# A change to a kernel

A Trainium2 kernel in raw Bass. Each change is traced through the code before it is run; then its result is given, and at the end why.

## The inputs

From the reference program:

~~~python
kernel_name = 'mk_sandwich_d1_jaxref_r8_9dc564'
~~~

The reference program's inputs, by name, type and shape:

~~~text
L0_attn_x: float32 [8, 256, 128]
L0_attn_W_qkv: float32 [128, 384]
L0_attn_b_qkv: float32 [384]
L0_attn_W_out: float32 [128, 128]
L0_attn_b_out: float32 [128]
L0_attn_rel_bias: float32 [257, 16]
L0_ffn_w1_w: float32 [512, 128]
L0_ffn_w1_s: float32 [512]
L0_ffn_w2_w: float32 [512, 128]
L0_ffn_w2_s: float32 [512]
L0_ffn_h1_w: float32 [512, 512]
L0_ffn_h1_s: float32 [512]
L0_ffn_h2_w: float32 [512, 512]
L0_ffn_h2_s: float32 [512]
L0_ffn_w3_w: float32 [128, 512]
L0_ffn_w3_s: float32 [128]
~~~

## The kernel

This version passes the check below. Parts that the changes do not touch are left out, as marked.

~~~python
import concourse.bass as bass
from concourse import mybir
from contextlib import ExitStack
F32 = mybir.dt.float32
F32R = mybir.dt.float32r
I32 = mybir.dt.int32
AX = mybir.AxisListType
ALU = mybir.AluOpType
ACT = mybir.ActivationFunctionType
B, S, D = 8, 256, 128
H, DK = 16, 8
HID = 512
P = 128
EPS = 1e-5
TOK = B * S
NT = TOK // P
TPB = S // P
MAX_REL = 128
REL = 2 * MAX_REL + 1
WIN = P + S
EXT = WIN + P - 1
CH = 512
NCH = TOK // CH
TPC = CH // P
BPC = CH // S
NK = HID // P
PAIRS = H // 2
GROUPS = H // 4
# ... lines 29 to 33 left out
RANGES = 2
RPAIRS = PAIRS // RANGES
W1, W2, W_H1, W_H2, W3 = 0, HID, 2 * HID, 2 * HID + NK * HID, 2 * HID + 2 * NK * HID
WCOLS = W3 + NK * D
WPIECE = 512
SLOTS = 4
G_SLOT, A1_SLOT, A2_SLOT = (0, 1, 2, 1), (3, 0, 0, 3), (1, 3, 2, 1)
G_HALF, A1_HALF, A2_HALF = (0, 1, 0, 1), (1, 0, 0, 1), (1, 0, 0, 1)
UNITS = ((0, 2), (2, 2), (4, 4), (8, 4), (12, 4))
# ... lines 43 to 52 stand in the diff
    return bass.AP(tensor=ap.tensor, offset=ap.offset + 2 * s * WIN,
                   ap=[list(ap.ap[0]), [WIN, 2], [P, 2], [1, S]])
def reverse(ap):
# ... lines 56 to 60 left out
def build(nc, x, wq, wk, wv, bqk, brows, bv, wo, bo, ext, w1, s1, w2, s2, h1, h1s, h2, h2s, w3, w3s,
          ident_in, out):
    ctx = ExitStack()
    with ctx:
        def sb(name, shape, dt=F32):
            return ctx.enter_context(nc.sbuf_tensor(name, shape, dt))
        def sem(name):
            return ctx.enter_context(nc.semaphore(name))
        ident = sb("ident", [P, P])
        identr = sb("identr", [P, P], F32R)
        wq_sb = sb("wq_sb", [P, D])
        wk_sb = sb("wk_sb", [P, D])
        wv_sb = sb("wv_sb", [P, D])
        wo_sb = sb("wo_sb", [P, D])
# ... lines 75 to 78 left out
        bv_bc = sb("bv_bc", [P, D])
        bo_bc = sb("bo_bc", [P, D])
        xs = sb("xs", [P, NT, D])
# ... lines 82 to 86 left out
        xn = sb("xn", [P, TPC, D])
# ... lines 88 to 93 left out
        def unit_of_parts(a, u):
            first, tiles = UNITS[u]
            at = first % TPC * P
            return qk_parts[first // TPC][:, a, :, at:at + tiles * P]
        qk_hi = [unit_of_parts(0, u) for u in range(NU)]
        qk_lo = [unit_of_parts(1, u) for u in range(NU)]
        row_w = w_lo[:, 0:2 * PAIRS * P].rearrange("p (a s n) -> p a s n", a=2, s=PAIRS)
# ... lines 101 to 110 stand in the diff
        ffn_parts = room[:, 0:2 * NK * CH * SLOTS].rearrange("p (q a k n) -> p q a k n", a=2, q=SLOTS, k=NK)
# ... lines 112 to 119 stand in the diff
        xT_of = (ring[:, 0:S], ring[:, S:2 * S], ring[:, 4 * S:4 * S + CH], xT[:, :], xT[:, :])
        oT = sb("oT", [P, 2, GROUPS, S])
        rsum = sb("rsum", [P, H])
        on = sb("on", [P, TPB, D])
# ... lines 124 to 130 stand in the diff
        w3s_sb = sb("w3s_sb", [P, 1])
        act_f = ring[:, 0:2 * NK * CH].rearrange("p (a k n) -> p a k n", a=2, k=NK)
        gate = raw[:, :, :].rearrange("p h c -> p (h c)")[:, 0:2 * CH].rearrange("p (a n) -> p a n", a=2)
        y3T = y_and_z[:, 0:CH]
        w_low_all_0 = xn[:, :, :].rearrange("p t d -> p (t d)")
        x_norm = (xn[:, 0:2, :], xn[:, 2:4, :], y_and_z[:, :].rearrange("p (t d) -> p t d", t=TPC), xn, xn)
        place = [ctx.enter_context(nc.psum_tensor(f"place{i}", [P, 2, 2 * S], F32)) for i in range(3)]
        pv = ctx.enter_context(nc.psum_tensor("pv", [P, 512], F32))
        misc = ctx.enter_context(nc.psum_tensor("misc", [P, 512], F32))
        bank = [place[0][:, 0, :], place[0][:, 1, :], place[1][:, 0, :], place[1][:, 1, :],
                place[2][:, 0, :], place[2][:, 1, :], pv[:, :], misc[:, :]]
# ... lines 142 to 162 left out
        raw_in = [sem(f"raw_in{s}") for s in range(PAIRS)]
        scales_in = sem("scales_in")
        ffn_w_in = [sem(f"ffn_w_in{i}") for i in range(5)]
        const_set = sem("const_set")
# ... lines 167 to 169 left out
        ones_set = sem("ones_set")
# ... lines 171 to 182 left out
        table_lo_set = sem("table_lo_set")
# ... lines 184 to 188 left out
        xT_set = sem("xT_set")
# ... lines 190 to 195 left out
        parts_out = [sem(f"parts_out{u}") for u in range(NU)]
        second_rows_in = sem("second_rows_in")
        rows_in = [[sem(f"rows_in{r}{p}") for p in range(2)] for r in range(RANGES)]
        mrow_in = [sem(f"mrow_in{r}") for r in range(RANGES)]
# ... lines 200 to 202 left out
        mrow_set = sem("mrow_set")
# ... lines 204 to 214 left out
        y_read = sem("y_read")
# ... lines 216 to 218 left out
        zT_ready = sem("zT_ready")
        z_hi_set = sem("z_hi_set")
        z_lo_set = sem("z_lo_set")
# ... lines 222 to 225 left out
        w_low_top_set = sem("w_low_top_set")
        w_low_row = sem("w_low_row")
# ... lines 228 to 256 left out
        LAST = NCH - 1
        ZERO_DMAS = 2
        MROW_DMAS = 2
        PARTS_OUT = 4 * 16
# ... lines 261 to 267 left out
        SPLIT_AT = ((), (0,), (1,), (2, 3), (4, 5, 6), (7, 8, 9), (10,), ())
        def wait_gate_low(eng, c, k):
# ... lines 270 to 277 stand in the diff
        def wait_max_place(eng, i):
            if 2 <= i < PAIRS:
                eng.wait_ge(ms_read, i - 1)
            elif i == PAIRS:
                eng.wait_ge(ms_read, PAIRS)
            elif i > PAIRS:
                eng.wait_ge(exp_done, i - PAIRS)
        def wait_score_place(eng, i):
            if i == 0:
                eng.wait_ge(rows_set, 2 * PAIRS)
            elif i == 1:
                eng.wait_ge(ms_read, PAIRS - 1)
            elif i + SHARED < B * PAIRS:
# ... lines 291 to 300 left out
        def load_table(eng, s):
            eng.dma_start(raw[:, 2 * s:2 * s + 2, :],
                          bass.AP(tensor=ext.tensor, offset=2 * s * EXT,
                                  ap=[[1, P], [EXT, 2], [1, WIN]])).then_inc(raw_in[s], 16)
        def send_mrow(eng, b, r):
            eng.wait_ge(mrow_set, b * RANGES + r + 1)
# ... lines 307 to 311 left out
        def _(sp):
            xv = x.rearrange("(t p) d -> p t d", p=P)
            def load_x(u):
                first, tiles = UNITS[u]
                sp.dma_start(xs[:, first:first + tiles, :], xv[:, first:first + tiles, :]).then_inc(x_in[u], 16)
            load_x(0)
            sp.dma_start(ident[:, :], ident_in).then_inc(ident_loaded, 16)
# ... lines 319 to 323 left out
            sp.wait_ge(ones_set, 2)
            for half in range(2):
                to = 64 * half + KROWS
                for rows, src in ((q_rows, zeros), (k_rows, ones)):
# ... lines 328 to 333 left out
            def store_twice(dram, first, step, src, done):
                plane, row = dram.ap[0][0], dram.ap[1][0]
                at = src.ap[0][0]
                sp.dma_start(bass.AP(tensor=dram.tensor, offset=dram.offset + first * plane,
# ... lines 338 to 340 left out
            def store_parts(u):
                first, tiles = UNITS[u]
                tok = slice(first * P, (first + tiles) * P)
                for i, dram in enumerate((q_dram, k_dram)):
                    sp.wait_ge(qk_hi_set, (u - 1) * 2 + i + 1)
                    hi = qk_hi[u][:, i, :].bitcast(F32)
                    if i == 0:
                        sp.dma_start(dram[0, :, tok], hi).then_inc(parts_out[u], 16)
                    else:
                        store_twice(dram[:, :, tok], 0, 2, hi, parts_out[u])
                    sp.wait_ge(qk_lo_set, (u - 1) * 2 + i + 1)
                    sp.dma_start(dram[1, :, tok], qk_lo[u][:, i, :].bitcast(F32)).then_inc(parts_out[u], 16)
            def row_dmas(b, first, pairs, done):
                for half in range(2):
                    for rows, dram, second in ((q_rows, q_dram, 0), (k_rows, k_dram, 1)):
                        for n in range(2):
                            to = 64 * half + n * 2 * DK
                            src = bass.AP(tensor=dram.tensor,
                                          offset=n * second * P * TOK + (half * HALF + first) * TOK + b * S,
                                          ap=[[H * TOK, 2 * DK], [TOK, pairs], [1, S]])
                            sp.dma_start(rows[to:to + 2 * DK, b % 2, first:first + pairs, :].bitcast(F32),
                                         src).then_inc(done, 16)
            def load_rows(b, r):
                if b % BPC == 0 and r == 0:
                    sp.wait_ge(parts_out[UNIT_OF[b]], PARTS_OUT)
                for half in range(2):
                    to = 64 * half + KROWS
                    sp.dma_start(q_rows[to:to + 1, b % 2, r * RPAIRS:(r + 1) * RPAIRS, :].bitcast(F32),
                                 zeros[0:RPAIRS, :].bitcast(F32)).then_inc(rows_in[r][b % 2], 16)
                row_dmas(b, r * RPAIRS, RPAIRS, rows_in[r][b % 2])
            store_parts(1)
            sp.wait_ge(parts_out[1], PARTS_OUT)
# ... lines 373 to 377 left out
            for b in range(B):
# ... lines 379 to 389 left out
                if b == 0:
                    for dst, src in ((wo_sb[:, :], wo), (bo_bc[:, :], bo.broadcast_to((P, D)))):
# ... lines 392 to 401 left out
            for c in range(NCH + 1):
                first, tiles = (c * TPC, TPC) if c < LAST else (LAST * TPC + (c - LAST) * TPB, TPB)
                sp.wait_ge(out_set, c + 1)
                sp.dma_start(ov[:, first:first + tiles, :], xs[:, first:first + tiles, :]).then_inc(out_done, 16)
            sp.wait_ge(out_done, (NCH + 1) * 16)
# ... lines 407 to 414 stand in the diff
            def inv_std(n, width, at=0):
                pool.wait_ge(var_set, n)
# ... lines 417 to 420 left out
            def table_high(s):
                pool.wait_ge(raw_in[s], 16)
                nc.gpsimd.tensor_copy(table_hi[:, 2 * s:2 * s + 2, :],
# ... lines 424 to 433 left out
                table_high(s)
            x_inv_std(3)
# ... lines 436 to 446 stand in the diff
                if piece * WPIECE < 4 * CH:
                    pool.wait_ge(parts_out[3], PARTS_OUT)
                elif piece * WPIECE < 8 * CH:
                    pool.wait_ge(parts_out[4], PARTS_OUT)
# ... lines 451 to 465 left out
                is_0 = xT[:, :] if last else w_hi[:, WCOLS - WPIECE:WCOLS]
                nc.gpsimd.tensor_scalar(is_0, w_lo[:, cols], 0.0, None, ALU.is_equal).then_inc(w_low_is_0_set, 1)
# ... lines 468 to 473 stand in the diff
                    inv_std((b - 1) * 2 + NU + 2, TPB)
                    pool.wait_ge(z_set, b)
# ... lines 476 to 488 left out
            inv_std((B - 1) * 2 + NU + 1, TPB)
            inv_std((B - 1) * 2 + NU + 2, TPB)
# ... lines 491 to 493 left out
            for half in range(2):
                inv_std(LAST + half + NU + 2 * B + 1, TPB, LAST * TPC + half * TPB)
        @block.vector
        def _(dve):
            nc.vector.memset(blank[:, :].bitcast(F32), 0.0).then_inc(blank_set, 1)
# ... lines 499 to 509 left out
            def normalize(dst, src, t, at=0):
                return nc.vector.tensor_scalar(dst, src, mv[:, at + t, 0:1], rstd[:, at + t:at + t + 1],
                                               ALU.subtract, ALU.mult)
            def x_moments(u):
                first, tiles = UNITS[u]
                dve.wait_ge(x_in[u], 16)
                moments(lambda t: xs[:, first + t, :], tiles, u * 2, first)
            def x_normalize(u):
                first, tiles = UNITS[u]
# ... lines 519 to 521 left out
                for t in range(tiles):
                    last = normalize(x_norm[u][:, t, :], xs[:, first + t, :], t, first)
# ... lines 524 to 532 left out
            def keep_v(u):
                first, tiles = UNITS[u]
# ... lines 535 to 559 left out
            nc.vector.tensor_scalar(minus_ident[:, :], ident[:, :], -1.0, None, ALU.mult).then_inc(minus_set, 1)
# ... lines 561 to 563 left out
            nc.vector.tensor_copy(identr[:, :], ident[:, :]).then_inc(identr_set, 1)
# ... lines 565 to 567 left out
            def maxima(b, s):
                dve.wait_ge(ms_ready, b * PAIRS + s + 1)
                nc.vector.tensor_reduce(
                    mx[:, s // RPAIRS, :, :, s % RPAIRS].rearrange("p i k -> p k i"),
                    max_tile(b * PAIRS + s)[:, :, :].rearrange("p k (i n) -> p k i n", i=TPB),
                    AX.X, ALU.max, negate=True).then_inc(ms_read, 1)
            def write_bias(i):
                wait_score_place(dve, i)
                nc.vector.tensor_copy(score_tile(i)[:, :, :].rearrange("p k (j n) -> p k j n", j=2),
                                      pair_windows(raw[:, :, :], i % PAIRS)).then_inc(bias_set_dve, 1)
            base = POST_MOMENTS
            def weigh(b, it):
                dve.wait_ge(o_ready, b * TPB + it + 1)
                heads = misc[:, :].rearrange("p (h c) -> p h c", h=H)
                n = b * 6 + base + 1 + it
                nc.vector.reciprocal(rsum[:, :], heads[:, :, DK]).then_inc(dve_order, 1)
                dve.wait_ge(dve_order, n)
                nc.vector.tensor_tensor(
                    on[:, it, :].rearrange("p (h d) -> p h d", h=H), heads[:, :, 0:DK],
                    rsum[:, :].rearrange("p (h o) -> p h o", o=1).broadcast_to((P, H, DK)),
                    ALU.mult).then_inc(on_set, 1)
            def attn_moments(b):
                dve.wait_ge(y_ready, b + 1)
                if b == 0:
                    dve.wait_ge(out_w_in, 32)
                nc.vector.tensor_tensor(y[:, :, :], misc[:, 0:TPB * D].rearrange("p (t d) -> p t d", t=TPB),
                                        bo_bc[:, :].rearrange("p (o d) -> p o d", o=1).broadcast_to((P, TPB, D)),
                                        ALU.add).then_inc(y_read, 1)
                dve.wait_ge(y_read, b + 1)
                moments(lambda t: y[:, t, :], TPB, b * 6 + base + 2)
            def residual(b):
                dve.wait_ge(rstd_set, b * 2 + NU + 1)
                for t in range(TPB):
                    last = normalize(y[:, t, :], y[:, t, :], t)
                last.then_inc(y_norm, 1)
                dve.wait_ge(y_norm, b + 1)
                xb = xs[:, TPB * b:TPB * b + TPB, :]
                nc.vector.tensor_tensor(xb, xb, y[:, :, :], ALU.add).then_inc(x1_set, 1)
                dve.wait_ge(x1_set, b + 1)
# ... lines 607 to 616 stand in the diff
                tok = slice(b * S, (b + 1) * S)
                nc.vector.tensor_tensor(z_parts[:, 1, tok], misc[:, 0:S], z_parts[:, 0, tok].bitcast(F32),
                                        ALU.subtract).then_inc(z_lo_set, 1)
            for s in range(PAIRS):
                maxima(0, s)
# ... lines 622 to 634 left out
            def largest_low():
                dve.wait_ge(w_low_all_0_set, WPIECES + 1)
                nc.vector.tensor_reduce(w_low_top[:, :], w_low_all_0, AX.X, ALU.min).then_inc(w_low_top_set, 1)
                dve.wait_ge(w_low_top_set, 1)
                nc.vector.tensor_scalar(w_low_top[:, :], w_low_top[:, :], 0.0, None,
                                        ALU.is_equal).then_inc(w_low_top_set, 1)
# ... lines 641 to 655 stand in the diff
                            q_and_k_low(3, s - 2)
                        if s == 4:
# ... lines 658 to 660 left out
                        if s == 7:
                            x_normalize(4)
# ... lines 663 to 674 stand in the diff
                            second_norm(b - 1)
                            if b in (2, 3):
# ... lines 677 to 684 stand in the diff
                for k in tiles:
                    dve.wait_ge((a1_hi_set, a2_hi_set)[i], c * NK + (k + 1))
# ... lines 687 to 690 left out
            def gate_product(c, k):
# ... lines 692 to 694 left out
                elif c == 3:
# ... lines 696 to 711 left out
            z_low(B - 2)
# ... lines 713 to 715 left out
            weigh(B - 1, 0)
# ... lines 717 to 720 left out
            weigh(B - 1, 1)
# ... lines 722 to 727 left out
            attn_moments(B - 1)
            layer_low(1, 0, (1,))
            residual(B - 1)
            layer_low(1, 0, (2, 3))
            second_norm(B - 1)
            layer_low(0, 1)
            layer_low(1, 1, (0, 1))
            z_low(B - 1)
# ... lines 736 to 757 left out
            def end_norm(half):
# ... lines 759 to 765 left out
                first = LAST * TPC + at
                xc = xs[:, first:first + TPB, :]
                nc.vector.tensor_tensor(xc, xc, xn[:, at:at + TPB, :], ALU.add).then_inc(out_set, 1)
# ... lines 769 to 784 left out
        def _(act):
# ... lines 786 to 789 left out
            act.dma_start(bv_bc[:, :], bv.broadcast_to((P, D))).then_inc(bv_in, 16)
            act.wait_ge(const_set, 1)
            nc.scalar.activation(table_loaded[:, :], mhalf[:, 0:1], ACT.Exp)
            def keep_xT(u):
# ... lines 794 to 796 left out
                nc.scalar.copy(xT_of[u], bank[TBANK[u]][:, T_AT[u]:T_AT[u] + UNITS[u][1] * P]).then_inc(xT_set, 1)
# ... lines 798 to 813 left out
            def keep_rows(s):
                act.wait_ge(row_less, s + 1)
                for i, rows in enumerate((q_rows, k_rows)):
# ... lines 817 to 836 left out
            def minus_max(b, r):
                act.wait_ge(mT_ready, b * RANGES + r + 1)
                if b > 0:
                    act.wait_ge(mrow_in[r], b * MROW_DMAS * 16)
                nc.scalar.copy(mrow[:, r, :], misc[0:2 * RPAIRS, 0:S]).then_inc(mrow_set, 1)
            keep_xT(2)
            take(PAIRS - 2)
            minus_max(0, 0)
# ... lines 845 to 849 left out
            def probabilities(b, s):
                act.wait_ge(st_ready, b * PAIRS + (s + 1))
                if not (b == 0 and s < PRING):
                    act.wait_ge(pv_ready, b * GROUPS + ((s - PRING) // 2 + 1))
                nc.scalar.activation(probs[:, s % PRING, :, :, :].rearrange("p k j n -> p (k j n)"),
                                     score_tile(b * PAIRS + s)[:, :, :].rearrange("p k n -> p (k n)"),
                                     ACT.Exp).then_inc(exp_done, 1)
            def write_bias(i):
                wait_score_place(act, i)
                nc.scalar.copy(score_tile(i)[:, :, :].rearrange("p k (j n) -> p k j n", j=2),
                               pair_windows(raw[:, :, :], i % PAIRS)).then_inc(bias_set, 1)
            def keep_weighted(b, g):
                act.wait_ge(pv_ready, b * GROUPS + (g + 1))
                nc.scalar.copy(oT[:, b % 2, g, :], reverse(pv[:, 0:S])).then_inc(oT_set, 1)
            def keep_onT(b):
                act.wait_ge(onT_ready, b + 1)
                nc.scalar.copy(onT[:, :], misc[:, 0:S]).then_inc(onT_set, 1)
            def keep_zT(b):
# ... lines 868 to 877 stand in the diff
                        if b > 0:
                            keep_weighted(b - 1, GROUPS - 1)
                        minus_max(b, 1)
                    if b == 0:
                        if s == 1:
                            keep_xT(3)
                        if s in (2, 3):
# ... lines 885 to 904 stand in the diff
            def gate_silu(c, k):
                n = c * NK + k
# ... lines 907 to 914 left out
            def layer(c, i, outputs=range(NK)):
# ... lines 916 to 918 left out
                for k in outputs:
# ... lines 920 to 922 left out
                    elif i == 0:
# ... lines 924 to 933 left out
            def keep_y3(c, first=False):
                act.wait_ge(y3_back, c + 1)
                if not first:
# ... lines 937 to 944 left out
            for n in range(3 * NK):
                if n == NK:
                    keep_zT(B - 2)
# ... lines 948 to 952 left out
            keep_onT(B - 1)
# ... lines 954 to 957 left out
            keep_zT(B - 1)
# ... lines 959 to 982 left out
        def _(pe):
            mm = nc.tensor.matmul
            def stream(o, weights, columns, count):
                for _ in range(count):
                    mm(o[:, 0:2 * P], weights[:, :], windows(columns[:, :], 0, 0, 2, P), start=True, stop=True,
                       skip_group_check=True)
# ... lines 989 to 1008 left out
            stream(bank[5], blank, blank, 3)
            def row_products(s):
                if s > 1:
                    pe.wait_ge(rows_set, 2 * (s - 1))
                for i in range(2):
                    pe.wait_ge(row_w_set[i], 2)
                    last = mm(bank[s % 2][:, i * S:(i + 1) * S], row_w[:, i, s, :], xT_of[0], start=(i == 0), stop=False,
                              skip_group_check=True)
                last.then_inc(row_ready, 1)
            def row_lows(s):
                pe.wait_ge(taken_set, 2 * s + 2)
                mm(bank[s % 2].rearrange("p (a n) -> p a n", a=2), minus_ident[:, :], taken[s % 2], start=False,
                   stop=True, skip_group_check=True).then_inc(row_less, 1)
            pe.wait_ge(xT_set, 1)
# ... lines 1023 to 1027 left out
            pe.wait_ge(xT_set, 2)
# ... lines 1029 to 1035 left out
            def max_scores(b, s):
                if s % RPAIRS == 0:
                    if b == 1:
                        pe.wait_ge(extra_in, 4 * 16)
                        pe.wait_ge(second_rows_in, SECOND_DMAS * 16)
                    else:
                        pe.wait_ge(rows_in[s // RPAIRS][b % 2], b // 2 * (ROW_DMAS + ZERO_DMAS) * 16)
                if b == 0:
                    pe.wait_ge(rows_set, 2 * s + 2)
                wait_max_place(pe, b * PAIRS + s)
                for it in range(TPB):
                    for half in range(2):
                        mm(max_tile(b * PAIRS + s)[:, half, it * S:(it + 1) * S],
                           rows(q_rows, b, half, s)[:, it * P:(it + 1) * P], rows(k_rows, b, half, s),
                           start=(it == 0), stop=False, skip_group_check=True)
            def max_bias(b, s):
                if b == 0:
                    pe.wait_ge(table_hi_pool, s + 1)
                for half in range(2):
                    last = mm(max_tile(b * PAIRS + s)[:, half, :], identr[:, :],
                              windows(table_hi[:, 2 * s + half, :], 0, P, 2, S),
                              start=False, stop=True, skip_group_check=True)
                last.then_inc(ms_ready, 1)
            def maxima_T(b, r):
                pe.wait_ge(ms_read, b * PAIRS + RPAIRS * (r + 1))
                for it in range(TPB):
                    last = nc.tensor.transpose(misc[0:2 * RPAIRS, it * P:(it + 1) * P],
                                               mx[:, r, it, :, :].rearrange("p k s -> p (k s)"), ident[:, :])
                last.then_inc(mT_ready, 1)
            def scores(b, s):
# ... lines 1066 to 1072 stand in the diff
                else:
                    pe.wait_ge(bias_set, biases_by(by_act, b, s))
                for j in range(2):
# ... lines 1076 to 1089 stand in the diff
            def weighted(b, g):
                if b * GROUPS + g > 0:
                    pe.wait_ge(oT_set, b * GROUPS + g)
                if b + 1 == B:
                    stream(pv, blank, blank, BLANKS[g])
                pe.wait_ge(exp_done, b * PAIRS + (2 * g + 2))
                if g == 0:
                    pe.wait_ge(v_set, max(UNIT_OF[b] + 1, 3))
                for j in range(2):
                    for r in range(4):
                        last = mm(pv[32 * r:32 * r + VC, 0:S], vx[:, b * TPB + j, 4 * g + r, :],
                                  probs[:, (2 * g + r // 2) % PRING, r % 2, j, :], start=(j == 0), stop=(j == 1))
                last.then_inc(pv_ready, 1)
            def back(b, it):
                if it == 0:
                    pe.wait_ge(oT_set, b * GROUPS + GROUPS)
                else:
                    pe.wait_ge(on_set, b * TPB + it)
                for g in range(GROUPS):
                    last = nc.tensor.transpose(misc[:, g * P:(g + 1) * P], oT[:, b % 2, g, it * P:(it + 1) * P],
                                               ident[:, :])
                last.then_inc(o_ready, 1)
            def heads_T(b):
                pe.wait_ge(on_set, b * TPB + TPB)
                for it in range(TPB):
                    last = nc.tensor.transpose(misc[:, it * P:(it + 1) * P], on[:, it, :], ident[:, :])
                last.then_inc(onT_ready, 1)
            def project(b):
                pe.wait_ge(onT_set, b + 1)
                for it in range(TPB):
                    last = mm(misc[:, it * P:(it + 1) * P], onT[:, it * P:(it + 1) * P], wo_sb[:, :],
                              start=True, stop=True)
                last.then_inc(y_ready, 1)
# ... lines 1123 to 1129 stand in the diff
                if s + 1 < PAIRS:
                    row_lows(s + 1)
# ... lines 1132 to 1135 left out
                max_scores(0, s)
                max_bias(0, s)
# ... lines 1138 to 1140 left out
                if s == 4:
                    pe.wait_ge(xT_set, 3)
                    maxima_T(0, 0)
                    q_and_k(2, 0)
                if s == 6:
                    pe.wait_ge(mrow_set, 1)
# ... lines 1147 to 1158 stand in the diff
                        if b == 2:
                            pe.wait_ge(xT_set, 5)
                        if b in (2, 3):
# ... lines 1162 to 1186 stand in the diff
                            back(b - 1, 0)
                        if s == 2:
                            back(b - 1, 1)
                        if s == 3:
                            heads_T(b - 1)
                        if s == 4:
# ... lines 1193 to 1203 stand in the diff
                            x_T(3)
                        if s == 2:
                            pe.wait_ge(xT_set, 4)
                            q_and_k(3, 0)
                        if s == 3:
                            pe.wait_ge(qk_lo_set, 5)
                            q_and_k(3, 1)
# ... lines 1211 to 1233 stand in the diff
                mm(o, w, hi, start=first, stop=False)
                done = mm(o, w, lo, start=False, stop=last and exact)
                if not exact:
                    mm(o, w_lo[:, weight], hi.bitcast(F32), start=False, stop=False)
                    done = mm(o, w_lo[:, weight], lo.bitcast(F32), start=False, stop=last)
# ... lines 1239 to 1241 left out
            def gate(c, k, exact):
# ... lines 1243 to 1246 left out
                elif n in (3, 4):
                    pe.wait_ge(gate_set, n - 2)
                elif n > 4:
# ... lines 1250 to 1253 left out
            def layer1(c, k, exact):
# ... lines 1255 to 1260 left out
                for j in range(NK):
                    if k == 0:
                        wait_gate_low(pe, c, j)
                    last = product(bank[A1_BANK[c][k]], columns(W_H1, j, k, HID), parts_of(G_SLOT[c], j), exact,
                                   first=(j == 0), last=(j == NK - 1))
                last.then_inc(a1_ready, 1)
            def layer2(c, k, exact):
# ... lines 1268 to 1272 left out
                for j in range(NK):
                    if k == 0:
                        pe.wait_ge(a1_lo_set, c * NK + (j + 1))
                    last = product(bank[A2_BANK[c][k]], columns(W_H2, j, k, HID), parts_of(A1_SLOT[c], j), exact,
                                   first=(j == 0), last=(j == NK - 1))
                last.then_inc(a2_ready, 1)
            def layer3(c, exact, first=False):
                if not first:
                    pe.wait_ge(y3_set, c)
                for j in range(NK):
                    pe.wait_ge(a2_lo_set, c * NK + (j + 1))
                    last = product(bank[7], columns(W3, j, 0, D), parts_of(A2_SLOT[c], j), exact,
                                   first=(j == 0), last=(j == NK - 1))
                last.then_inc(y3_ready, 1)
            def last_layer3(exact):
                pe.wait_ge(a2_set, 2 * NK + 3)
                def part(half, j):
                    x = [p[:, half * S:(half + 1) * S] for p in parts_of(A2_SLOT[LAST], j)]
                    return product(bank[Y3_BANK[half]][:, 0:S], columns(W3, j, 0, D), x, exact,
                                   first=(j == 0), last=(j == NK - 1))
# ... lines 1293 to 1297 left out
                for half in range(2):
                    part(half, NK - 1).then_inc(last_y3_ready[half], 1)
# ... lines 1300 to 1315 left out
            def ffn(exact):
                whole(gate, 0, exact, (0, 1, 2))
                norm_T(B - 2)
                pe.wait_ge(oT_set, B * GROUPS)
# ... lines 1320 to 1324 left out
                pe.wait_ge(z_lo_set, B - 1)
# ... lines 1326 to 1340 left out
                pe.wait_ge(y_read, B)
# ... lines 1342 to 1344 left out
                pe.wait_ge(z_lo_set, B)
# ... lines 1346 to 1392 left out
        for half in range(2):
# ... lines 1394 to 1419 left out
~~~

## The check

Each version is built for the chip and then run in the instruction-level simulator with its race detector on. The run must end, and the outputs must be finite and agree with the reference within bounds. A version can fail by a data race, a semaphore race, a deadlock, NaN or inf, wrong values, a read of memory that it has not written, or a refusal by the build. The simulator fills memory that was never written with NaN and refuses most reads of bytes that still belong to an earlier tile.

## Change 1, to the kernel above

~~~diff
--- before.py
+++ after.py
@@ -43,10 +43,11 @@
 NU = len(UNITS)
 UNIT_OF = (0, 1, 2, 2, 3, 3, 4, 4)
 SLOT_HEAD = [s + HALF * k for s in range(PAIRS) for k in range(2)]
-BY_PE = (7,)
+BY_PE = ()
 BY_DVE = (2, 5)
-LAST_BY_DVE = (1, 2, 4, 5, 6)
-LOW_AT_SLOT = {2 * s + k: 2 * i + k for i, s in enumerate(BY_PE) for k in range(2)}
+LAST_BY_PE = (3, 6)
+LAST_BY_DVE = (1, 2, 4, 5, 7)
+LOW_PAIRS = BY_PE + tuple(s for s in LAST_BY_PE if s not in BY_PE)
 def windows(ap, start, step, count, width):
     return bass.AP(tensor=ap.tensor, offset=ap.offset + start, ap=[list(ap.ap[0]), [step, count], [1, width]])
 def pair_windows(ap, s):
@@ -101,10 +102,10 @@
         taken = [qk_parts[0][:, n, :, 0:S] for n in range(2)]
         raw = sb("raw", [P, H, WIN])
         hi_at, lo_at = 0, H * WIN
-        rows_at = lo_at + 2 * len(BY_PE) * WIN
+        rows_at = lo_at + 2 * len(LOW_PAIRS) * WIN
         room = sb("room", [P, max(rows_at + 4 * PAIRS * S, 2 * NK * CH * SLOTS)], F32R)
         table_hi = room[:, hi_at:lo_at].rearrange("p (h c) -> p h c", h=H)
-        table_lo = room[:, lo_at:rows_at].rearrange("p (h c) -> p h c", h=2 * len(BY_PE))
+        table_lo = room[:, lo_at:rows_at].rearrange("p (h c) -> p h c", h=2 * len(LOW_PAIRS))
         q_rows = room[:, rows_at:rows_at + 2 * PAIRS * S].rearrange("p (a h n) -> p a h n", a=2, h=PAIRS)
         k_rows = room[:, rows_at + 2 * PAIRS * S:rows_at + 4 * PAIRS * S].rearrange(
             "p (a h n) -> p a h n", a=2, h=PAIRS)
@@ -112,8 +113,8 @@
         vx = sb("vx", [P, NT, H, VC])
         mx = sb("mx", [P, RANGES, TPB, 2, RPAIRS])
         mrow = sb("mrow", [2 * RPAIRS, RANGES, S], F32R)
-        zeros = sb("zeros", [2 * PAIRS, S], F32R)
-        ones = sb("ones", [2 * PAIRS, S], F32R)
+        zeros_and_ones = sb("zeros_and_ones", [32 + 2 * PAIRS, S], F32R)
+        zeros, ones = zeros_and_ones[0:2 * PAIRS, :], zeros_and_ones[32:32 + 2 * PAIRS, :]
         blank = sb("blank", [P, P], F32R)
         ring = sb("ring", [P, PRING * 4 * S])
         probs = ring[:, :].rearrange("p (a k j n) -> p a k j n", a=PRING, k=2, j=2)
@@ -124,7 +125,9 @@
         onT = sb("onT", [P, S])
         y_and_z = sb("y_and_z", [P, 2 * TPB * D])
         y = y_and_z[:, 0:TPB * D].rearrange("p (t d) -> p t d", t=TPB)
-        z = y_and_z[:, TPB * D:2 * TPB * D].rearrange("p (t d) -> p t d", t=TPB)
+        z_odd = sb("z_odd", [P, TPB * D])
+        z_places = (y_and_z[:, TPB * D:2 * TPB * D], z_odd[:, :])
+        z = [z_places[b % 2].rearrange("p (t d) -> p t d", t=TPB) for b in range(B)]
         w_low_top = sb("w_low_top", [P, 1])
         w_low_any = sb("w_low_any", [1, 1])
         hs = sb("hs", [P, 4, NK])
@@ -270,8 +273,10 @@
             eng.wait_ge((g_lo_pool, g_lo_dve)[k % 2], c * (NK // 2) + k // 2 + 1)
         def by_dve(b):
             return BY_DVE if b + 1 < B else LAST_BY_DVE
+        def by_pe(b):
+            return BY_PE if b + 1 < B else LAST_BY_PE
         def by_act(b):
-            return tuple(s for s in range(PAIRS) if s not in BY_PE + by_dve(b))
+            return tuple(s for s in range(PAIRS) if s not in by_pe(b) + by_dve(b))
         BLANKS = (2, 2, 2, 6, 6)
         def biases_by(by, b, s):
             return sum(len(by(n)) for n in range(b)) + sum(i <= s for i in by(b))
@@ -407,8 +412,9 @@
         @block.gpsimd
         def _(pool):
             nc.gpsimd.memset(mhalf[:, :], -0.5).then_inc(const_set, 1)
+            nc.gpsimd.memset(zeros_and_ones[:, :].bitcast(F32), 1.0).then_inc(ones_set, 1)
+            pool.wait_ge(ones_set, 1)
             nc.gpsimd.memset(zeros[:, :].bitcast(F32), 0.0).then_inc(ones_set, 1)
-            nc.gpsimd.memset(ones[:, :].bitcast(F32), 1.0).then_inc(ones_set, 1)
             nc.gpsimd.memset(row_w, 0.0).then_inc(row_zeros, 1)
             nc.gpsimd.memset(vx[:, :, :, DK:VC], 1.0).then_inc(const_set, 1)
             pool.wait_ge(const_set, 2)
@@ -436,11 +442,14 @@
             pool.wait_ge(xn_set, 4)
             table_high(6)
             table_high(7)
-            for i, s in enumerate(BY_PE):
+            def table_low(s):
+                i = LOW_PAIRS.index(s)
                 pool.wait_ge(table_hi_pool, s + 1)
                 nc.gpsimd.tensor_tensor(table_lo[:, 2 * i:2 * i + 2, :], raw[:, 2 * s:2 * s + 2, :],
                                         table_hi[:, 2 * s:2 * s + 2, :].bitcast(F32),
                                         ALU.subtract).then_inc(table_lo_set, 1)
+            for s in BY_PE:
+                table_low(s)
             x_inv_std(4)
             def split_weights(piece):
                 pool.wait_ge(ffn_w_in[matrix_of(piece)], 16)
@@ -468,6 +477,8 @@
                 pool.wait_ge(w_low_is_0_set, piece + 1)
                 nc.gpsimd.tensor_tensor(w_low_all_0, w_low_all_0, is_0 if last else is_0.bitcast(F32),
                                         ALU.mult).then_inc(w_low_all_0_set, 1)
+            for s in LOW_PAIRS[len(BY_PE):]:
+                table_low(s)
             for b in range(B):
                 if b > 0:
                     inv_std((b - 1) * 2 + NU + 1, TPB)
@@ -607,10 +618,10 @@
                 moments(lambda t: xs[:, b * TPB + t, :], TPB, b * 6 + base + 4)
             def second_norm(b):
                 dve.wait_ge(rstd_set, b * 2 + NU + 2)
-                if b > 0:
-                    dve.wait_ge(zT_ready, b)
+                if b > 1:
+                    dve.wait_ge(zT_ready, b - 1)
                 for t in range(TPB):
-                    last = normalize(z[:, t, :], xs[:, b * TPB + t, :], t)
+                    last = normalize(z[b][:, t, :], xs[:, b * TPB + t, :], t)
                 last.then_inc(z_set, 1)
             def z_low(b):
                 dve.wait_ge(z_hi_set, b + 1)
@@ -641,15 +652,18 @@
             def any_low():
                 dve.wait_ge(w_low_row, 1)
                 nc.vector.tensor_reduce(w_low_any[:, :], misc[0:1, 0:P], AX.X, ALU.max).then_inc(w_low_any_set, 1)
-            for b in range(B):
+            for s in range(2):
+                if s in BY_DVE:
+                    dve.wait_ge(raw_in[s], 16)
+                    write_bias(s)
+            for b in range(B - 1):
                 for s in range(PAIRS):
-                    if b + 1 < B:
-                        maxima(b + 1, s)
-                    if b + 1 == B and s + 1 in by_dve(b) and s == 0:
-                        write_bias(b * PAIRS + s + 1)
+                    maxima(b + 1, s)
                     if s + 2 in by_dve(b):
                         if b == 0:
                             dve.wait_ge(raw_in[s + 2], 16)
+                        write_bias(b * PAIRS + s + 2)
+                    elif (s + 2) % PAIRS < 2 and (s + 2) % PAIRS in BY_DVE and b + 2 < B:
                         write_bias(b * PAIRS + s + 2)
                     if b == 0:
                         if s in (2, 3):
@@ -663,12 +677,8 @@
                     if b > 0:
                         if s in (1, 2):
                             weigh(b - 1, s - 1)
-                        if s == 3 and b + 1 == B:
-                            largest_low()
                         if s == 4:
                             attn_moments(b - 1)
-                            if b + 1 == B:
-                                any_low()
                         if s == 5:
                             residual(b - 1)
                         if s == 6:
@@ -677,8 +687,26 @@
                                 q_and_k_low(4, b - 2)
                             if b == 4:
                                 keep_v(4)
-                        if s == 7 and b + 1 < B:
-                            z_low(b - 1)
+                            if b + 2 == B:
+                                z_low(b - 2)
+                        if s == 7:
+                            if b + 2 == B:
+                                write_bias((b + 1) * PAIRS + 1)
+                                z_low(b - 1)
+                            elif b > 1:
+                                z_low(b - 2)
+            first = (B - 1) * PAIRS
+            write_bias(first + 2)
+            weigh(B - 2, 0)
+            write_bias(first + 4)
+            write_bias(first + 5)
+            weigh(B - 2, 1)
+            write_bias(first + LAST_BY_DVE[-1])
+            largest_low()
+            attn_moments(B - 2)
+            any_low()
+            residual(B - 2)
+            second_norm(B - 2)
             base3 = base + 6 * B
             def layer_low(c, i, tiles=range(NK)):
                 slot, half = ((A1_SLOT, A1_HALF), (A2_SLOT, A2_HALF))[i]
@@ -868,10 +896,10 @@
                 act.wait_ge(zT_ready, b + 1)
                 nc.scalar.copy(z_parts[:, 0, b * S:(b + 1) * S], misc[:, 0:S]).then_inc(z_hi_set, 1)
             write_bias(0)
-            for b in range(B):
+            for b in range(B - 1):
                 for s in range(PAIRS):
                     ahead = b * PAIRS + s + 1
-                    if ahead < B * PAIRS and ahead % PAIRS in by_act(ahead // PAIRS):
+                    if ahead % PAIRS in by_act(ahead // PAIRS):
                         write_bias(ahead)
                     probabilities(b, s)
                     if s == 0:
@@ -885,20 +913,39 @@
                             q_and_k_high(3, s - 2)
                     if s == 3 and b > 0:
                         keep_onT(b - 1)
-                    if s == 5 and b + 1 < B:
+                    if s == 5:
                         minus_max(b + 1, 0)
                     if s >= 2 and s % 2 == 0:
                         keep_weighted(b, s // 2 - 1)
                     if s == 6:
                         if b == 1:
                             keep_xT(4)
+                            for u in range(1, 3):
+                                act.wait_ge(parts_out[u], PARTS_OUT)
                         if b in (2, 3):
                             q_and_k_high(4, b - 2)
-                    if s == 7 and b > 0 and b + 1 < B:
-                        if b == 1:
-                            for u in range(1, 3):
-                                act.wait_ge(parts_out[u], PARTS_OUT)
-                        keep_zT(b - 1)
+                        if b + 2 == B:
+                            keep_zT(b - 2)
+                    if s == 7:
+                        if b + 2 == B:
+                            keep_zT(b - 1)
+                        elif b > 1:
+                            keep_zT(b - 2)
+            last = B - 1
+            probabilities(last, 0)
+            keep_weighted(last - 1, GROUPS - 1)
+            minus_max(last, 1)
+            probabilities(last, 1)
+            probabilities(last, 2)
+            keep_weighted(last, 0)
+            probabilities(last, 3)
+            probabilities(last, 4)
+            keep_weighted(last, 1)
+            keep_onT(last - 1)
+            probabilities(last, 5)
+            probabilities(last, 6)
+            keep_weighted(last, 2)
+            probabilities(last, 7)
             nc.scalar.activation(table_loaded[:, :], mhalf[:, 0:1], ACT.Silu)
             keep_weighted(B - 1, GROUPS - 1)
             act.wait_ge(scales_in, 80)
@@ -1066,7 +1113,7 @@
                 if s % RPAIRS == 0:
                     pe.wait_ge(mrow_in[s // RPAIRS], (b + 1) * MROW_DMAS * 16)
                 tile = score_tile(b * PAIRS + s)
-                if s in BY_PE:
+                if s in by_pe(b):
                     wait_score_place(pe, b * PAIRS + s)
                 elif s in by_dve(b):
                     pe.wait_ge(bias_set_dve, biases_by(by_dve, b, s))
@@ -1076,14 +1123,14 @@
                     for half in range(2):
                         last = mm(tile[:, half, j * S:(j + 1) * S],
                                   rows(k_rows, b, half, s)[:, j * P:(j + 1) * P], rows(q_rows, b, half, s),
-                                  start=(s in BY_PE and j == 0), stop=False, skip_group_check=True)
-                if s not in BY_PE:
+                                  start=(s in by_pe(b) and j == 0), stop=False, skip_group_check=True)
+                if s not in by_pe(b):
                     last.then_inc(st_ready, 1)
             def score_bias(b, s):
-                if b == 0:
-                    pe.wait_ge(table_lo_set, BY_PE.index(s) + 1)
+                low = LOW_PAIRS.index(s)
+                pe.wait_ge(table_lo_set, low + 1)
                 for half in range(2):
-                    for part in (table_hi[:, 2 * s + half, :], table_lo[:, LOW_AT_SLOT[2 * s + half], :]):
+                    for part in (table_hi[:, 2 * s + half, :], table_lo[:, 2 * low + half, :]):
                         last = mm(score_tile(b * PAIRS + s)[:, half, :], identr[:, :], windows(part, 0, P, 2, S),
                                   start=False, stop=True, skip_group_check=True)
                 last.then_inc(st_ready, 1)
@@ -1123,7 +1170,7 @@
             def norm_T(b):
                 pe.wait_ge(z_set, b + 1)
                 for it in range(TPB):
-                    last = nc.tensor.transpose(misc[:, it * P:(it + 1) * P], z[:, it, :], ident[:, :])
+                    last = nc.tensor.transpose(misc[:, it * P:(it + 1) * P], z[b][:, it, :], ident[:, :])
                 last.then_inc(zT_ready, 1)
             pe.wait_ge(identr_set, 1)
             for s in range(PAIRS):
@@ -1147,12 +1194,10 @@
                     q_and_k(2, 1)
             pe.wait_ge(qk_lo_set, 3)
             v(2)
-            for b in range(B):
-                more = b + 1 < B
+            for b in range(B - 1):
                 for s in range(PAIRS):
-                    if more or s not in BY_PE:
-                        scores(b, s)
-                    if s == 6 and 1 <= b <= 4:
+                    scores(b, s)
+                    if s == 6 and b > 0:
                         pe.wait_ge(mrow_set, b * RANGES + 3)
                         if b == 1:
                             x_T(4)
@@ -1162,25 +1207,24 @@
                             q_and_k(4, b - 2)
                         if b == 4:
                             v(4)
-                    if more:
-                        max_scores(b + 1, s)
-                        max_bias(b + 1, s)
-                    if s in BY_PE and more:
+                        if b == 5:
+                            stream(misc, blank, blank, BLANKS[0])
+                        if b + 2 == B:
+                            norm_T(b - 2)
+                    max_scores(b + 1, s)
+                    max_bias(b + 1, s)
+                    if s in BY_PE:
                         score_bias(b, s)
-                    if s + 1 in BY_PE and not more:
-                        scores(b, s + 1)
-                        score_bias(b, s + 1)
                     if s == 0:
                         if b > 0:
                             weighted(b - 1, GROUPS - 1)
-                        if b > 1:
-                            pe.wait_ge(z_lo_set, b - 1)
                         if b == 0:
                             pe.wait_ge(qk_lo_set, 4)
+                        if b > 2:
+                            pe.wait_ge(z_lo_set, b - 2)
                         maxima_T(b, 1)
-                    else:
-                        if s % 2 == 0:
-                            weighted(b, s // 2 - 1)
+                    elif s % 2 == 0:
+                        weighted(b, s // 2 - 1)
                     if b > 0:
                         if s == 1:
                             pe.wait_ge(mrow_set, b * RANGES + 2)
@@ -1193,11 +1237,6 @@
                             if b == 1:
                                 pe.wait_ge(out_w_in, 32)
                             project(b - 1)
-                            if not more:
-                                pe.wait_ge(y_read, b)
-                                pe.wait_ge(w_low_top_set, 2)
-                                mm(misc[0:1, 0:P], w_low_top[:, :], ident[:, :], start=True,
-                                   stop=True).then_inc(w_low_row, 1)
                     if b == 0:
                         if s == 1:
                             pe.wait_ge(mrow_set, 2)
@@ -1211,23 +1250,47 @@
                         if s == 4:
                             pe.wait_ge(qk_lo_set, 6)
                             v(3)
-                    if s == 5 and more:
+                    if s == 5:
                         if b == 0:
                             pe.wait_ge(v_set, 4)
                         else:
                             pe.wait_ge(y_read, b)
                         maxima_T(b + 1, 0)
-                    if s == 7 and b > 0 and more:
-                        if b == 1:
-                            pe.wait_ge(xT_set, 5)
-                        elif b in (2, 3):
+                    if s == 7 and b > 1:
+                        if b in (2, 3):
                             pe.wait_ge(qk_lo_set, 5 + b)
                         elif b == 4:
                             pe.wait_ge(v_set, 5)
-                        else:
-                            pe.wait_ge(mrow_set, b * RANGES + 3)
-                        norm_T(b - 1)
-            weighted(B - 1, GROUPS - 1)
+                        elif b + 2 == B:
+                            pe.wait_ge(z_lo_set, b - 1)
+                        norm_T(b - 1 if b + 2 == B else b - 2)
+            def last_scores(s):
+                scores(B - 1, s)
+                if s in LAST_BY_PE:
+                    score_bias(B - 1, s)
+            last_scores(0)
+            pe.wait_ge(z_lo_set, B - 2)
+            maxima_T(B - 1, 1)
+            weighted(B - 2, GROUPS - 1)
+            last_scores(1)
+            pe.wait_ge(mrow_set, B * RANGES)
+            back(B - 2, 0)
+            last_scores(2)
+            weighted(B - 1, 0)
+            last_scores(3)
+            back(B - 2, 1)
+            last_scores(4)
+            weighted(B - 1, 1)
+            heads_T(B - 2)
+            last_scores(5)
+            last_scores(6)
+            project(B - 2)
+            weighted(B - 1, 2)
+            last_scores(7)
+            pe.wait_ge(y_read, B - 1)
+            pe.wait_ge(w_low_top_set, 2)
+            mm(misc[0:1, 0:P], w_low_top[:, :], ident[:, :], start=True, stop=True).then_inc(w_low_row, 1)
+            weighted(B - 1, 3)
             def product(o, weight, x, exact, first=True, last=True):
                 hi, lo = x
                 w = w_hi[:, weight]
~~~

### Trace

1. Hunks in order.
 - BY_PE becomes (), LAST_BY_PE=(3,6), LAST_BY_DVE=(1,2,4,5,7), LOW_PAIRS=(3,6).
 - `room`: table_lo doubles, and q_rows/k_rows shift.
 - `zeros`/`ones` become slices of one 48-partition tensor.
 - `z` becomes two buffers, with z_odd new.
 - by_pe(b) enters by_act.
 - Pool: memset order, table_low moved after the definition of `split_weights`.
 - DVE: second_norm waits zT_ready b-1; write_bias, z_low and the last batch are rewritten.
 - ACT: keep_zT moves one batch later; last batch unrolled.
 - PE: by_pe in scores, score_bias waits in every batch, norm_T moves later, misc waits change, last batch unrolled.

2. Space. rows_at = 16·384 + 4·384 = 7680, plus 4·8·256 = 8192, gives 15872. The max is still 2·4·512·4 = 16384, so `room` does not grow. z_odd adds 256 fp32 = 1024 B; merging zeros and ones removes 1024 B. The net is zero.

3. Memsets. Pool writes 1.0 over 48 partitions and increments ones_set to 1. Do the two overlapping writes race? `pool.wait_ge(ones_set, 1)` separates them, and SP's `wait_ge(ones_set, 2)` follows the zero write. Each slice has 16 partitions; `zeros[0:RPAIRS, :]` still slices legally, and the start at partition 32 is read by DMA. Some DMA lines using these names are left out.

4. table_low(3), table_low(6). Each waits table_hi_pool, 4 and 7, and reads raw of pairs 3 and 6. Operands are SBUF on Pool, as in the former pair 7. Gate overlays raw columns 0..1023, which are pairs 0 and 1, so the later reads do not meet it. PE waits `table_lo_set, low + 1`, 1 then 2. ffn slot 1 overlays table_lo, but its writers consume matmuls that follow score_bias on PE, and matmuls complete in program order.

5. Pair 7 is now biased by ACT in b=0. Is raw_in[7] known to ACT? Explicit ACT waits are left out. The printed chain gives it: `max_bias(0,7)` waits table_hi_pool 8, Pool waited raw_in[7], DVE maxima(0,7) follows, and ms_read 8 precedes the ms_read 14 that rotation of three places implies for tile 7. The branch giving 14 is left out; however, scores for earlier tiles also trail this chain, since ACT's exp of (0,0) needs scores(0,0), issued by PE after all `max_bias(0,s)`. ACT waits st_ready 1 for that before writing bias 7. Closed by printed lines.

6. Bias counts. Batches 0..6: ACT six (0,1,3,4,6,7), DVE two. Last: ACT only pair 0, so scores(7,0) wants 43; `ahead`=56 at b=6,s=7 makes the 43rd. DVE has 14, then tiles 57,58,60,61,63 make 15..19, matching pairs 1,2,4,5,7. PE takes 59 and 62. Each tile has exactly one seeder.

7. PSUM bits. For PE pairs, `start=(s in by_pe(b) and j == 0)` clears each half's bank; j=0 and j=1 then set all 512 columns, and the bias adds. Tile 63, seeded by DVE and accumulated with start=False, finds bits set by earlier full-width writes. A first_mm clears the bank's bits but later writes set them, as the Trainium skill's PSUM page states.

8. z parity. second_norm(2) at b=3 needs zT_ready 1, from norm_T(0) at b=2,s=7. second_norm(5) at b=6,s=6 needs 4, from norm_T(3) at b=5. second_norm(6) needs 5 and reuses the buffer of b=4; second_norm(7) needs 6 and reuses that of b=5. All precede.

9. misc with norm_T moved. b=1,s=7 no longer waits xT_set 5. Can maxima_T(2,1) overwrite an unread x_T(4)? Before it PE runs `scores(2,0)`, needing bias_set 13, incremented by ACT's write_bias(16) at b=1,s=7, after keep_xT(4) at s=6; ACT is strict FIFO. weighted(1,3) also waits exp_done 16. Ordered.

10. b=3,s=0 waits z_lo_set 1 (z_low(0), b=2); b=6 waits 4 (z_low(3)). b=5,s=6 waits mrow_set 13 before the blank stream into misc, then norm_T(3) at s=7 needs only PE order. b=6,s=6: mrow_set 15 from minus_max(7,0), norm_T(4). At s=7: z_lo_set 5, then norm_T(5). The last maxima_T waits 6 = z_low(5).

11. Does b=6 lock? At s=6 PE issues norm_T(4) before max_scores; ACT reaches keep_zT(4) after weighted(6,2), which PE issues without waiting for z_lo. DVE has maxima(7,6), second_norm(5), z_low(4). At s=7 ACT's bias 56 needs ms_read up to 63, already given; DVE's bias 57 follows its own maxima(7,7), ms_read 64; then z_low(5) gets z_hi from ACT. No cycle.

12. Last batch. weighted(6,3) has exp_done 56. minus_max(7,1) follows keep_weighted(6,3), freeing mrow_set 16; back(6,0) has oT_set 28. DVE 58 goes before weigh(6,0). weighted(7,0) needs exps 57 and 58. last_scores(3) seeds itself. back(6,1) needs on_set 13. Then 60 and 61 need the exps of tiles 57 and 58, done. weighted(7,1) needs exp_done 60. heads_T needs on_set 14, given by weigh(6,1). project needs onT_set 7, which ACT gives before exp 5. Tile 62 reuses tile 59's place, and its exp was already required. last_scores(7) needs DVE 63, gated by exp of tile 60, which ACT runs before keep_weighted(7,1). y_read 7 and w_low_top_set 2 both follow. The exact wait_score_place tail is left out; a three-place rotation fits all of it.

13. misc in that stretch: mrow_set 16, on_set 13, on_set 14, onT_set 7, and y_read 7 each guard the next writer. any_low reads before second_norm(6) on DVE, and norm_T(6) waits z_set 7. oT alternates by b%2, so keep_weighted(7,0) does not touch what back(6,1) reads.

14. ACT's parts_out waits for units 1 and 2 still precede its first keep_zT, now at b=2. z_lo_set totals 8, so the FFN waits B-1 and B hold. dve_order keeps weigh, weigh, moments, moments.

15. No fault found. The riskiest access is maxima_T(2,1) into misc after x_T(4), closed by `pe.wait_ge(bias_set, ...)` in scores(2,0) and ACT order. Residual risk lies in the left-out score-place tail. The forecast is that the version passes.

Verdict before the run: it passes the check (chance of passing: 84 in 100).

### Result

The version passed the check.

## Why change 1 passed

A near version failed with a data race:

~~~text
RaceCondition: Serialization hazard (Pool instruction with Q7 core 2 writing SBUF partitions 32-47 then Pool instruction with Q7 core 0 writing SBUF partitions 32-47): the earlier instruction is Pool instruction #5 and engine Pool is only synchronized with Pool instructions through #4 when the current instruction issues; two Q7 cores both reading, or both writing, the same 16 SBUF partitions at the same time can corrupt data and hang the Pool engine (seen on trn2 hardware). Make the Pool engine wait for the earlier instruction's completion before it issues the current one.
Earlier instruction:
[cut]
~~~

From that version to this one:

~~~diff
--- before.py
+++ after.py
@@ -413,6 +413,7 @@
         def _(pool):
             nc.gpsimd.memset(mhalf[:, :], -0.5).then_inc(const_set, 1)
+            nc.gpsimd.memset(zeros_and_ones[:, :].bitcast(F32), 1.0).then_inc(ones_set, 1)
+            pool.wait_ge(ones_set, 1)
             nc.gpsimd.memset(zeros[:, :].bitcast(F32), 0.0).then_inc(ones_set, 1)
-            nc.gpsimd.memset(ones[:, :].bitcast(F32), 1.0).then_inc(ones_set, 1)
             nc.gpsimd.memset(row_w, 0.0).then_inc(row_zeros, 1)
             nc.gpsimd.memset(vx[:, :, :, DK:VC], 1.0).then_inc(const_set, 1)
@@ -652,4 +653,8 @@
                 dve.wait_ge(w_low_row, 1)
                 nc.vector.tensor_reduce(w_low_any[:, :], misc[0:1, 0:P], AX.X, ALU.max).then_inc(w_low_any_set, 1)
+            for s in range(2):
+                if s in BY_DVE:
+                    dve.wait_ge(raw_in[s], 16)
+                    write_bias(s)
             for b in range(B - 1):
                 for s in range(PAIRS):
~~~

The easiest place to break was the Pool memset of the merged `zeros_and_ones`, where `ones` now starts at partition 32. A Pool instruction counts its Q7 cores from its operand's start partition (settled fact), so a memset of `ones` alone puts core 0 on partitions 32-47. A Pool memset starting at partition 0 and reaching 47 puts core 2 there.

The near version kept `nc.gpsimd.memset(ones[:, :].bitcast(F32), 1.0)` with no Pool wait before it, and its message reports that pair: core 2, then core 0, on 32-47. The message is cut before it names the earlier instruction, but by elimination it is the `mhalf` memset: the only other Pool compute instruction printed before the `ones` memset is the `zeros` memset, which stays on partitions 0-15. The shape of `mhalf` is not printed. The rule is in the message: Pool must wait for the earlier completion.

This version writes 1.0 over all 48 partitions from partition 0, so core 2 again serves 32-47. The `zeros` memset keeps core 0 on 0-15, and `pool.wait_ge(ones_set, 1)` orders the overlapping writes. In the kernel before the change `ones` was its own 16-partition tensor; its placement at partition 0 is inferred. The other differing lines, the DVE loop over `range(2)`, do nothing here because `BY_DVE = (2, 5)`.

The elsewhere moved `norm_T` and misc waits hold by the printed counts. The simulator pass settles nothing about the chip.

The trace in hindsight. The forecast was right, but by a partial route. Step 3 treated the memsets only as overlapping writes ordered by `pool.wait_ge(ones_set, 1)`; it never asked which Q7 core serves partitions 32-47, the point the near version broke. Step 15 named `maxima_T(2,1)` as the riskiest access instead. Recounted, steps 6 and 8 to 10 hold: 43 ACT biases, 19 DVE biases, `bias_set` 13, `z_lo_set` 1, 4, 5 and 6. Steps 11 and 12 leaned on the left-out tail of `wait_score_place` and a guessed three-place rotation; step 5 mentioned that rotation but closed its question with printed lines. The pass shows no race or deadlock there in the simulator, without confirming the guessed waits.

To carry over. When a tensor that Pool writes moves to a nonzero start partition, recount which Q7 core serves each 16-partition group in it and in earlier Pool instructions on those partitions. Where the core differs, look for a Pool wait on the earlier instruction.
